# A change to a kernel

A Trainium2 kernel in raw Bass. Each change is traced through the code before it is run; then its result is given, and at the end why.

## The inputs

From the reference program:

~~~python
kernel_name = 'mk_early_fusion_d4_tok_img256_r4_585b4f'
~~~

The reference program's inputs, by name, type and shape:

~~~text
x: float32 [4, 1, 64, 64]
txt: float32 [4, 512, 64]
L0_tok_W: float32 [64, 64]
L0_tok_b: float32 [64]
L0_attn_qkv_w: float32 [64, 192]
L0_attn_qkv_b: float32 [192]
L0_attn_proj_w: float32 [64, 64]
L0_attn_proj_b: float32 [64]
L0_attn_ln1_g: float32 [64]
L0_attn_ln1_b: float32 [64]
L0_attn_w1: float32 [64, 256]
L0_attn_b1: float32 [256]
L0_attn_w2: float32 [256, 64]
L0_attn_b2: float32 [64]
L0_attn_ln2_g: float32 [64]
L0_attn_ln2_b: float32 [64]
L0_ffn_Wq_pk: float32 [64, 512]
L0_ffn_pk_keys: float32 [2, 64, 8, 32]
L0_ffn_Wq: float32 [64, 512]
L0_ffn_keys_table: float32 [32768, 64]
L0_ffn_values_table: float32 [32768, 64]
L0_ffn_Wo: float32 [512, 64]
L1_attn_u_w: float32 [192, 64]
L1_attn_u_b: float32 [192]
L1_attn_v_w: float32 [192, 64]
L1_attn_v_b: float32 [192]
L1_attn_o_w: float32 [64, 192]
L1_attn_o_b: float32 [64]
L1_attn_t_w: float32 [64, 64]
L1_attn_t_b: float32 [64]
L1_attn_pos_w: float32 [8, 1]
L1_attn_pos_b: float32 [8]
L1_attn_rpe_lw: float32 [3, 8, 8]
L1_attn_rpe_lb: float32 [3, 8]
L1_attn_out_w: float32 [192, 8]
L1_attn_out_b: float32 [192]
L1_ffn_ln1_w: float32 [64]
L1_ffn_ln2_w: float32 [64]
L1_ffn_wq: float32 [64, 64]
L1_ffn_wk: float32 [32, 64]
L1_ffn_wv: float32 [32, 64]
L1_ffn_wo: float32 [64, 64]
L1_ffn_router_w: float32 [8, 64]
L1_ffn_w1: float32 [8, 170, 64]
L1_ffn_w2: float32 [8, 64, 170]
L1_ffn_w3: float32 [8, 170, 64]
L2_attn_w_in: float32 [192, 64]
L2_attn_b_in: float32 [192]
L2_attn_w_out: float32 [64, 64]
L2_attn_b_out: float32 [64]
L2_attn_gate_w1: float32 [16, 64]
L2_attn_gate_b1: float32 [16]
L2_attn_gate_w2: float32 [1, 16]
L2_attn_gate_b2: float32 [1]
L2_ffn_w1s: float32 [255, 64]
L2_ffn_b1s: float32 [255]
L2_ffn_w2s: float32 [255, 64, 64]
L2_ffn_b2s: float32 [255, 64]
L3_attn_q_weight: float32 [64, 64]
L3_ffn_sW1: float32 [64, 64]
L3_ffn_sb1: float32 [64]
L3_ffn_sW2: float32 [64, 128]
L3_ffn_sb2: float32 [128]
L3_ffn_sW3: float32 [128, 64]
L3_ffn_sb3: float32 [64]
L3_ffn_eW1: float32 [4, 64, 128]
L3_ffn_eb1: float32 [4, 128]
L3_ffn_eW2: float32 [4, 128, 64]
L3_ffn_eb2: float32 [4, 64]
L3_ffn_eW3: float32 [4, 64, 64]
L3_ffn_eb3: float32 [4, 64]
L3_ffn_gW: float32 [64, 4]
L3_ffn_gb: float32 [4]
~~~

## The kernel

This version passes the check below. Parts that the changes do not touch are left out, as marked.

~~~python
from contextlib import ExitStack
import numpy as np
import concourse.bass as bass
from concourse import mybir
from concourse.alu_op_type import AluOpType as ALU
F32 = mybir.dt.float32
U32 = mybir.dt.uint32
BF16 = mybir.dt.bfloat16
ACT = mybir.ActivationFunctionType
AX = mybir.AxisListType
P = 128
B = 4
PATCHES = 64
TEXT = 512
SEQ = PATCHES + TEXT
D = 64
CH = 5
PAD = CH * P
TAIL = SEQ - 4 * P
T = B * CH
COLS = T * P
BANK = 512
GROUPS = COLS // BANK
LN_EPS = 1e-5
NEG = -1e30
class Steps:
    def __init__(self, engine, semaphore):
        self.engine, self.semaphore, self.before, self.count = engine, semaphore, 0, 0
# ... lines 29 to 35 left out
    def do(self, instruction):
        self.add(instruction)
        self.settle()
    def enter_loop(self, turn, per_turn):
        self.outside = self.before + self.count
        self.before, self.count, self.per_turn = turn * per_turn + self.outside, 0, per_turn
    def leave_loop(self, turns):
        assert self.count == self.per_turn, (self.count, self.per_turn)
        self.before, self.count = self.outside + turns * self.per_turn, 0
def wait_apart(engine, passed):
    engine.sem_inc(passed, 1)
class Stage:
# ... lines 48 to 61 left out
    def sb(self, name, shape, dtype=F32):
        return self.stack.enter_context(self.nc.sbuf_tensor(f"{self.name}_{name}", shape, dtype))
    def sem(self, name):
        s = self.nc.alloc_semaphore(f"{self.name}_{name}")
        self.sems.append(s)
        return s
# ... lines 68 to 73 left out
        def _(sp):
            for s in semaphores:
                sp.sem_inc(s, value)
# ... lines 77 to 85 left out
            def _(sp):
                for to, of in loads:
                    sp.dma_start(to, of).then_inc(landed, 16)
                sp.wait_ge(landed, 16 * len(loads))
# ... lines 90 to 95 left out
            def _(sp):
                for to, of in loads:
                    sp.dma_start(to, of).then_inc(self.landed, 16)
# ... lines 99 to 101 left out
            def _(sp):
                sp.wait_ge(self.landed, self.total)
# ... lines 104 to 133 left out
            def _(pe):
                pe.wait_ge(landed, 32)
                for b in range(B):
                    last = nc.tensor.matmul(core.psum[0:PATCHES, 0, b * D:(b + 1) * D],
                                            pixels[:, b * PATCHES:(b + 1) * PATCHES], weights[:, :],
                                            start=True, stop=True)
                last.then_inc(products, 1)
            @block.vector
            def _(dve):
                dve.wait_ge(products, 1)
                dve.wait_ge(ones_set, 4)
                nc.vector.tensor_copy(h_b[0:PATCHES, :, 0, :],
                                      core.psum[0:PATCHES, 0, 0:B * D].rearrange("p (b d) -> p b d", d=D)
                                      ).then_inc(copied, 1)
def norm_steps(nc, steps, dve, x, out, sq, stat, std_ready, var_ready, eps, use_mean=True, groups=None):
    width = x.shape[-1]
# ... lines 150 to 162 left out
        for lo in range(0, T, 4):
# ... lines 164 to 166 left out
def norm_stage(nc, core, name, src, eps=LN_EPS, use_mean=True, gain=None, shift=None, first=None,
               dst=None, turn=True):
# ... lines 169 to 171 left out
        stat = st.sb("stat", [P, 4, T])
        stat2 = st.sb("stat2", [P, 4, T])
        rows = st.sb("rows", [P, 2, D])
        vec, var, std, var2, std2, ready, turned, drained, landed = (
            st.sem(n) for n in ("vector_steps", "var_ready", "std_ready", "var2_ready", "std2_ready",
                                "dst_ready", "turned", "drained", "rows_landed"))
# ... lines 178 to 180 left out
            def _(sp):
                for k, v in enumerate(vecs):
                    sp.dma_start(rows[:, k, :], v.partition_broadcast(P)).then_inc(landed, 16)
# ... lines 184 to 217 left out
def turn_stage(nc, core, name, jobs, tiles=T):
    with Stage(nc, name) as st:
        turned, by_scalar, by_vector = st.sem("turned"), st.sem("drained_scalar"), st.sem("drained_vector")
# ... lines 221 to 233 left out
            def _(act):
                for n, ((dst, width, _), g) in enumerate(banks):
                    if n % 2 == 0:
                        act.wait_ge(turned, n + 1)
                        nc.scalar.activation(dst[0:width, g * BANK:g * BANK + full(g) * P], core.psum[0:width, n % 8, 0:full(g) * P],
                                             ACT.Copy).then_inc(by_scalar, 1)
            @block.vector
            def _(dve):
                for n, ((dst, width, _), g) in enumerate(banks):
                    if n % 2 == 1:
                        dve.wait_ge(turned, n + 1)
                        nc.vector.tensor_copy(dst[0:width, g * BANK:g * BANK + full(g) * P], core.psum[0:width, n % 8, 0:full(g) * P]
                                              ).then_inc(by_vector, 1)
def product_stage(nc, core, name, terms, width, use, engine="vector", tiles=T, loads=None):
# ... lines 248 to 270 left out
def wide_product_stage(nc, core, name, outputs, use, engine="scalar", loads=None):
# ... lines 272 to 308 left out
            def _(dve):
                dve.wait_ge(cast, 1)
                nc.vector.tensor_tensor(x, x, part1[:, :], ALU.subtract).then_inc(less, 1)
                dve.wait_ge(cast, 2)
                dve.wait_ge(less, 1)
                nc.vector.tensor_tensor(s13[D:P, :], x[D:P, :], part2[D:P, :], ALU.subtract)
# ... lines 315 to 319 left out
        first, less, second, third, moved = (st.sem(n) for n in ("first", "less", "second", "third", "moved"))
# ... lines 321 to 368 left out
        vec = st.sem("vector_steps")
        with nc.Block() as block:
            @block.vector
            def _(dve):
                steps = Steps(dve, vec)
                for out, a, b in sums:
                    steps.do(nc.vector.tensor_tensor(out, a, b, ALU.add))
# ... lines 376 to 378 left out
        qkv = st.sb("qkv", [P, T, 3 * D + 1])
        qk, v1 = qkv[:, :, 0:2 * D], qkv[:, :, 2 * D:3 * D + 1]
        sq = st.sb("sq", [P, T, 2 * D])
        stat = st.sb("stat", [P, 3, 2 * T])
# ... lines 383 to 393 left out
        projected, copied, copied_v, vec, act_steps, norm_ready, root_ready, feats, turned, drained, consts = (
            st.sem(n) for n in ("projected", "copied", "copied_by_vector", "vector_steps", "scalar_steps", "norm_ready",
                                "root_ready", "features_ready", "turned", "drained", "consts"))
        ps = core.psum
        with nc.Block() as block:
            @block.gpsimd
            def _(pool):
                nc.gpsimd.memset(qkv[:, :, 3 * D:3 * D + 1], 1.0).then_inc(consts, 1)
                nc.gpsimd.memset(upper[:, :], 1.0).then_inc(consts, 1)
                pool.wait_ge(consts, 2)
                nc.gpsimd.affine_select(out=upper[:, :], in_=upper[:, :], compare_op=ALU.is_ge, fill=0.0,
                                        base=0, pattern=[[1, P]], channel_multiplier=-1)
# ... lines 406 to 457 left out
        scored, scored_rest, kept, kept_rest, weighed, divided = (
            st.sem(n) for n in ("scored_diagonal", "scored_rest", "kept_diagonal", "kept_rest", "weighed", "divided"))
# ... lines 460 to 545 left out
def set_stage(nc, name, fills):
    with nc.Block() as block:
        @block.gpsimd
        def _(pool):
            for ap, value in fills:
                nc.gpsimd.memset(ap, value)
class CausalAttention:
# ... lines 553 to 555 left out
    def __init__(self, nc, core, st, d, scale, fetches=(2, 1), parts=None):
        self.nc, self.core, self.d, self.scale, self.fetches = nc, core, d, scale, fetches
        self.width = [P * (c + 1) for c in range(CH - 1)] + [SEQ]
# ... lines 559 to 561 left out
        self.parts, self.dq = parts, parts or d
# ... lines 563 to 568 left out
            self.ident16 = st.sb("ident16", [P, P], BF16)
# ... lines 570 to 572 left out
        self.mask = st.sb("mask", [P, 2 * PAD - P])
        self.probs = st.sb("probs", [P, sum(self.width)])
        self.pT = st.sb("pT", [P, 7 * P + CH * TAIL])
        self.stat = st.sb("stat", [P, 2, CH, 4])
# ... lines 577 to 584 left out
    def begin(self):
        nc, mask = self.nc, self.mask
        with nc.Block() as block:
            @block.sync
            def _(sp):
                for s in self.semaphores:
                    sp.sem_inc(s, self.BEGIN)
            if self.parts:
                @block.scalar
                def _(act):
                    nc.scalar.activation(self.ident16[:, :], self.core.ident[:, :], ACT.Copy)
            @block.gpsimd
            def _(pool):
                nc.gpsimd.memset(mask[:, :], 0.0).then_inc(self.set, 1)
                if self.fetches and not self.parts and self.k_at > self.dq:
                    nc.gpsimd.memset(self.qk1[:, :, :, :], 0.0)
                pool.wait_ge(self.set, 1)
                nc.gpsimd.affine_select(out=mask[:, :], in_=mask[:, :], compare_op=ALU.is_ge, fill=NEG,
                                        base=PAD - P, pattern=[[-1, 2 * PAD - P]], channel_multiplier=1)
    def pool_fetch(self, pool, n, u, q, k, v):
        nc = self.nc
        pool.wait_ge(self.turned, self.BEGIN + 2 * n - 2)
        nc.gpsimd.tensor_copy(self.qk1[:, u, :, 0:self.dq], q).then_inc(self.fetched[u], 1)
        nc.gpsimd.tensor_copy(self.qk1[:, u, :, self.k_at:self.k_at + self.dq], k).then_inc(self.fetched[u], 1)
        pool.wait_ge(self.weighed, self.BEGIN + CH * n - CH)
        nc.gpsimd.tensor_copy(self.v1[:, u, :, :], v).then_inc(self.v_fetched[u], 1)
    def pe_turn(self, pe, m, u, tail):
        nc, ps = self.nc, self.core.psum
# ... lines 613 to 630 left out
        nc, ps = self.nc, self.core.psum
        lo, hi = (BANK, SEQ) if tail else (0, BANK)
        dve.wait_ge(self.turned, self.BEGIN + 2 * n + (2 if tail else 1))
        for part, to in enumerate((self.qT, self.kT)):
# ... lines 635 to 640 left out
        nc, ps, w, r = self.nc, self.core.psum, self.width[c], self.rows[c]
# ... lines 642 to 646 left out
        last = nc.tensor.matmul(ps[0:r, bank, 0:min(w, BANK)], q, self.kT[:, u, 0:min(w, BANK)], start=True, stop=True)
# ... lines 648 to 651 left out
        nc, ps = self.nc, self.core.psum
# ... lines 653 to 661 left out
        nc, ps, d, r, n = self.nc, self.core.psum, self.d, self.rows[c], 2 * m + u
# ... lines 663 to 672 left out
    def pe_start(self, pe, m, u):
        for tail in (False, True):
            self.pe_turn(pe, m, u, tail)
        self.pe_score(pe, 2 * m + u, u, 0)
        self.pe_score(pe, 2 * m + u, u, 1)
    def pe_head(self, pe, m, u, more):
# ... lines 679 to 692 left out
    def act_head(self, act, n, u):
        nc, ps, stat = self.nc, self.core.psum, self.stat
        def copy(c):
            act.wait_ge(self.p_turned, self.BEGIN + CH * n + c + 1)
            act.wait_ge(self.weighed, self.BEGIN + CH * n + (-2, -1, 1, 2, 0)[c])
# ... lines 698 to 706 left out
        for c in range(CH):
            r, w = self.rows[c], self.width[c]
            act.wait_ge(self.peaked, self.BEGIN + CH * n + c + 1)
            nc.scalar.activation(self.probs[0:r, self.prob_at[c]:self.prob_at[c] + w], self.probs[0:r, self.prob_at[c]:self.prob_at[c] + w], ACT.Exp, bias=stat[0:r, u, c, 1:2],
                                 scale=self.scale, accum_out=stat[0:r, u, c, 2:3]).then_inc(self.exped, 1)
# ... lines 712 to 714 left out
    def dve_norm(self, dve, steps, n, u, out_of):
        nc, ps, d = self.nc, self.core.psum, self.d
        parts = ((0, CH - 1, P), (CH - 1, CH, TAIL))
        dve.wait_ge(self.weighed, self.BEGIN + CH * n + CH)
        for lo, hi, r in parts:
            steps.add(nc.vector.reciprocal(self.stat[0:r, u, lo:hi, 3], self.stat[0:r, u, lo:hi, 2]))
        steps.settle()
        for lo, hi, r in parts:
            nc.vector.tensor_tensor(out_of(lo, hi, r), ps[0:r, 1, lo * d:hi * d].rearrange("p (c d) -> p c d", d=d),
                                    over(self.stat[0:r, u, lo:hi, 3], d), ALU.mult).then_inc(self.normed, 1)
    STEPS = CH + 2
    def dve_start(self, dve, n, u):
        for tail in (False, True):
            self.dve_turn(dve, n, u, tail)
    def dve_head(self, dve, steps, n, u, more, carry, out_of, out_before=None):
        nc, ps, stat = self.nc, self.core.psum, self.stat
        flat = ps[:, :, :].rearrange("p b n -> p (b n)")
        for c in range(CH):
            r, w, at = self.rows[c], self.width[c], self.SCORE_BANK[c] * BANK
            dve.wait_ge(self.scored, self.BEGIN + CH * n + c + 1)
            dve.wait_ge(self.p_turned, self.BEGIN + CH * n + c - CH + 1)
            wait_apart(dve, self.passed_dve)
            steps.do(nc.vector.tensor_tensor_reduce(
                self.probs[0:r, self.prob_at[c]:self.prob_at[c] + w], flat[0:r, at:at + w], self.mask[0:r, PAD - P - c * P:PAD - P - c * P + w],
                1.0, -3e38, ALU.add, ALU.max, stat[0:r, u, c, 0:1]))
            nc.vector.tensor_scalar(stat[0:r, u, c, 1:2], stat[0:r, u, c, 0:1], -self.scale, None, ALU.mult
                                    ).then_inc(self.peaked, 1)
            if c == 1 and carry:
                self.dve_norm(dve, steps, n - 1, 1 - u, out_before)
            if more and c in (1, 2):
# ... lines 745 to 800 stand in the diff
LOWEST = -3e38
PAIRS = HEADS // 2
TOKENS = B * SEQ
TILES = TOKENS // P
CHUNKS = KEYS // 2
GROUP_TILES = (2, 4, 4, 4, 4)
STRIPS = ((0, 1, 16), (1, 1, 8), (2, 1, 5), (3, 1, 4), (4, 1, 3), (5, 3, 2), (8, 8, 1))
PAIRED = sum(n * w for _, n, w in STRIPS)
STRIP_AT = [sum(n * w for _, n, w in STRIPS[:i]) for i in range(len(STRIPS))]
class RetrievedAttention(CausalAttention):
    def __init__(self, nc, core, st, w_q, kept):
        super().__init__(nc, core, st, D, 1.0, fetches=None)
        self.w_q, self.kept = w_q, kept
        self.kv = st.sb("kv", [P, 2, SEQ])
        self.kT = self.kv[:, :, :]
        self.qT = st.sb("qT_padded", [P, 2, SEQ])
    def begin(self):
        super().begin()
        set_stage(self.nc, "peer_q_padding", [(self.qT[D:P, :, :], 0.0)])
    def sp_fetch(self, sp, n):
        b, h = n // HEADS, n % HEADS
        if n >= 2:
            sp.wait_ge(self.scored, self.BEGIN + CH * (n - 1))
        sp.dma_start(self.kv[:, n % 2, :], self.kept[h, :, b * SEQ:(b + 1) * SEQ]).then_inc(self.fetched[n % 2], 16)
    def pe_turn(self, pe, m, u, tail):
        nc, ps, n = self.nc, self.core.psum, 2 * m + u
        b, h = n // HEADS, n % HEADS
        pe.wait_ge(self.fetched[u], 16 * (m + 1))
        pe.wait_ge(self.qk_copied, self.BEGIN + 4 * n + (1 if tail else 0))
        lo, hi = (BANK, SEQ) if tail else (0, BANK)
        last = nc.tensor.matmul(ps[0:D, 0, 0:hi - lo], self.w_q[:, h * D:(h + 1) * D],
                                self.core.xnT[:, b * PAD + lo:b * PAD + hi], start=True, stop=True)
# ... lines 833 to 836 left out
        last.then_inc(self.turned, 1)
    def dve_turn(self, dve, n, u, tail):
        nc, ps = self.nc, self.core.psum
        lo, hi = (BANK, SEQ) if tail else (0, BANK)
        dve.wait_ge(self.turned, self.BEGIN + 2 * n + (2 if tail else 1))
        nc.vector.tensor_scalar(self.qT[0:D, u, lo:hi], ps[0:D, 0, 0:hi - lo], 0.125, None, ALU.mult
                                ).then_inc(self.qk_copied, 1)
        if tail:
            dve.wait_ge(self.weighed, self.BEGIN + CH * (n - 1))
            nc.vector.tensor_copy(self.v1[:, u, 0:CH - 1, :], ps[:, 0, D:CH * D].rearrange("p (c d) -> p c d", d=D)
                                  ).then_inc(self.qk_copied, 1)
            nc.vector.tensor_copy(self.v1[0:TAIL, u, CH - 1, :], ps[0:TAIL, 0, CH * D:(CH + 1) * D]
                                  ).then_inc(self.qk_copied, 1)
    def pe_weigh(self, pe, m, u, c):
        nc, ps, d, r, n = self.nc, self.core.psum, self.d, self.rows[c], 2 * m + u
        if c == 0:
            pe.wait_ge(self.normed, self.BEGIN + 2 * n)
# ... lines 854 to 858 left out
        last.then_inc(self.weighed, 1)
def dense_rows_stage(nc, core, I, norm, kept):
    with Stage(nc, "pk") as at:
# ... lines 862 to 885 left out
        inverse = at.sb("inverse", [P, TOP])
# ... lines 887 to 890 left out
        parts = at.sb("parts", [P, 2, 3, BANK], BF16)
        left = at.sb("left", [P, BANK])
        E = at.sb("E", [P, 2, BANK])
# ... lines 894 to 904 left out
        ps = core.psum
# ... lines 906 to 918 left out
        width = lambda k: GROUP_TILES[jobs[k][0]] * P
        with nc.Block() as block:
# ... lines 921 to 969 left out
            def _(pe):
# ... lines 971 to 1006 left out
                def spread_chunk(n):
                    k, c = n // CHUNKS, n % CHUNKS
                    g, h = jobs[k]
                    N = width(k)
# ... lines 1011 to 1017 left out
                def weigh_chunk(n):
                    k, c = n // CHUNKS, n % CHUNKS
                    N = width(k)
# ... lines 1021 to 1258 left out
def retrieval_stage(nc, core, I, norm):
    with Stage(nc, "peer") as st:
# ... lines 1261 to 1263 left out
        kept = nc.dram_tensor("peer_kept", (HEADS, P, TOKENS), F32, kind="Internal").ap()
        dense_rows_stage(nc, core, I, norm, kept)
        loads.arrive()
        O = st.sb("O", [P, T, HEADS * D])
        o1 = st.sb("o1", [P, 2, HEADS * D])
        set_stage(nc, "peer_padding", [(O[TAIL:P, CH - 1::CH, :], 0.0)])
        A = RetrievedAttention(nc, core, st, w_q, kept)
        A.begin()
        o_turned, o_copied, o_projected, o_added, vec = (
            st.sem(n) for n in ("o_turned", "o_copied", "o_projected", "o_added", "vector_steps"))
        ps = core.psum
        TERMS = HEADS * D // P
        out_of = lambda b, h: (lambda lo, hi, r: O[0:r, b * CH + lo:b * CH + hi, h * D:(h + 1) * D])
        with nc.Block() as block:
            @block.sync
            def _(sp):
                for n in range(B * HEADS):
                    A.sp_fetch(sp, n)
# ... lines 1282 to 1310 left out
                def copy(b):
                    for t in range(b * CH, (b + 1) * CH):
                        act.wait_ge(o_turned, t + 1)
                        if t >= 2:
                            act.wait_ge(o_projected, t - 1)
                        nc.scalar.activation(o1[:, t % 2, :], ps[:, 6 + t % 2, :], ACT.Copy).then_inc(o_copied, 1)
# ... lines 1317 to 1346 left out
TOKEN_ROWS = [min(P, SEQ - P * c) for c in range(CH)]
def root_stage(nc, core, name, x, sq, stat, scale, eps, ones=None):
    with Stage(nc, name) as st:
        vec, squared, rooted = st.sem("vector_steps"), st.sem("squared"), st.sem("rooted")
# ... lines 1351 to 1361 left out
            def _(act):
                act.wait_ge(squared, 1)
                nc.scalar.activation(stat[:, 0, :], stat[:, 0, :], ACT.Sqrt).then_inc(rooted, 1)
# ... lines 1365 to 1367 left out
        stat = st.sb("stat", [P, 3, LAGS])
        act_in = st.sb("act_in", [RPE + 1, SPAN])
        made, squared, rooted, ready, vec, turned, turned_copied, copied, ones = (
            st.sem(n) for n in ("made", "squared", "rooted", "ready", "vector_steps", "turned", "turned_copied",
                                "copied", "ones"))
        ps, third = core.psum, SPAN // 3
# ... lines 1374 to 1377 left out
            def _(pool):
                nc.gpsimd.memset(act_in[:, :], 1.0).then_inc(ones, 1)
# ... lines 1380 to 1502 left out
                def _(dve):
                    steps = Steps(dve, vec)
                    for f in range(FCH):
                        dve.wait_ge(copied, f + 1)
                        if f:
                            dve.wait_ge(multiplied, f)
                        cross(dve, nc.vector, steps, f, y[:, f, 0, :, :], (0, 0, 1, 1), (t1, t2), ALU.subtract, multiplied)
# ... lines 1510 to 1518 left out
            inverted, gated = at.sem("inverted"), at.sem("gated")
# ... lines 1520 to 1564 left out
        def _(act):
            nc.scalar.activation(x, x, ACT.Silu)
def top_two_stage(nc, core, name, scores, weight, experts, renorm):
    E = experts
    with Stage(nc, name) as st:
        peak, total = st.sb("peak", [P, T]), st.sb("total", [P, T])
        above = st.sb("above", [P, T, E, E])
        same = st.sb("same", [P, T, E, E])
        before = st.sb("before", [P, E, E])
        rank = st.sb("rank", [P, T, E])
        vec, shifted, exped, consts = (st.sem(n) for n in ("vector_steps", "shifted", "exped", "consts"))
        with nc.Block() as block:
            @block.gpsimd
            def _(pool):
                nc.gpsimd.memset(before[:, :, :], 1.0).then_inc(consts, 1)
                pool.wait_ge(consts, 1)
                nc.gpsimd.affine_select(out=before[:, :, :], in_=before[:, :, :], compare_op=ALU.is_gt, fill=0.0,
                                        base=0, pattern=[[1, E], [-1, E]], channel_multiplier=0).then_inc(consts, 1)
            @block.scalar
            def _(act):
                act.wait_ge(shifted, 1)
                nc.scalar.activation(scores, scores, ACT.Exp).then_inc(exped, 1)
                if renorm == "softmax":
                    act.wait_ge(shifted, 2)
                    nc.scalar.activation(weight, weight, ACT.Exp).then_inc(exped, 1)
# ... lines 1590 to 1621 left out
Q_HEADS = 4
HD = D // Q_HEADS
# ... lines 1624 to 1626 left out
def gated_experts_stage(nc, core, I, weight, acc, x, loads_x):
    with Stage(nc, "moe") as st:
# ... lines 1629 to 1639 left out
        part = st.sb("part", [P, 2, 4, D])
# ... lines 1641 to 1644 left out
        ps = core.psum
        U = 2 * EXPERTS
        with nc.Block() as block:
# ... lines 1648 to 1674 left out
            def _(act):
                with act.Fori(0, GROUPS) as g:
                    for u in range(U):
                        act.wait_ge(raised, START + U * g + u + 1)
                        act.wait_ge(gated, START + U * g + max(u - 2, 0))
                        nc.scalar.activation(act1[:, u % 3, :], ps[0:HALF, u % 3, :], ACT.Silu).then_inc(activated, 1)
            @block.vector
            def _(dve):
                with dve.Fori(0, GROUPS) as g:
# ... lines 1684 to 1690 left out
                    for e in range(EXPERTS):
                        if e + 1 < EXPERTS:
                            gate(e + 1)
                        n = EXPERTS * g + e
                        dve.wait_ge(lowered, START + n + 1)
                        nc.vector.tensor_tensor(part[:, e % 2, :, :], ps[:, 6 + e % 2, 0:4 * D].rearrange("p (t d) -> p t d", d=D),
                                                over(weight[:, bass.ds(4 * g, 4), e], D), ALU.mult).then_inc(scaled, 1)
                        dve.wait_ge(scaled, START + n + 1)
                        dve.wait_ge(added, START + n)
# ... lines 1700 to 1706 stand in the diff
        cast, less = st.sem("cast"), st.sem("less")
        x = qkv[:, :, 0:2 * D]
        head = lambda a: a.rearrange("p t (h d) -> p t h d", h=Q_HEADS)
        def place(copy, to, column, k, which):
            copy(head(to[:, :, :])[:, :, :, column * HD:(column + 1) * HD], head(part[k][:, :, which * D:(which + 1) * D]))
        with nc.Block() as block:
            @block.scalar
            def _(act):
                copy = lambda to, of: nc.scalar.activation(to, of, ACT.Copy)
                copy(part[0][:, :, :], x).then_inc(cast, 1)
                act.wait_ge(cast, 1)
                for column in (0, 1):
                    place(copy, q_parts, column, 0, 0)
                act.wait_ge(less, 1)
                copy(part[1][:, :, :], rest[:, :, :]).then_inc(cast, 1)
                act.wait_ge(cast, 2)
                for column in (2, 3):
                    place(copy, q_parts, column, 1, 0)
# ... lines 1725 to 1730 stand in the diff
                    place(nc.gpsimd.tensor_copy, k_parts, column, 0, 1)
            @block.vector
            def _(dve):
                dve.wait_ge(cast, 1)
                nc.vector.tensor_tensor(rest[:, :, :], x, part[0][:, :, :], ALU.subtract).then_inc(less, 1)
                dve.wait_ge(cast, 2)
                dve.wait_ge(less, 1)
                nc.vector.tensor_tensor(part[2][:, :, :], rest[:, :, :], part[1][:, :, :], ALU.subtract).then_inc(less, 1)
                place(nc.vector.tensor_copy, k_parts, 3, 1, 1)
                dve.wait_ge(less, 2)
                place(nc.vector.tensor_copy, q_parts, 5, 2, 0)
                place(nc.vector.tensor_copy, k_parts, 4, 2, 1)
def rotary_experts_stage(nc, core, I, norm):
    with Stage(nc, "rot") as st:
        spare = st.sb("spare", [P, T, D])
        with Stage(nc, "rot_attn") as at:
            width = 5 * D
            w_in = at.sb("w_in", [P, width])
            w_out = at.sb("w_out", [P, D])
            cos, sin = at.sb("cos", [P, CH, HD]), at.sb("sin", [P, CH, HD])
            qkv = at.sb("qkv", [P, T, width])
            yT = at.sb("yT", [P, COLS])
# ... lines 1753 to 1755 left out
            norm()
            norm_stage(nc, core, "rot_rms1", core.xn, eps=1e-6, use_mean=False, gain=I["rms1_w"], dst=spare)
            product_stage(nc, core, "rot_qkv", [(lambda t: core.xnT[:, t * P:(t + 1) * P], w_in[:, :])], width,
                          lambda t0, t1, made: nc.scalar.activation(qkv[:, t0:t1, :], made, ACT.Copy), engine="scalar", loads=loads)
            with Stage(nc, "rope") as rt:
                vec = rt.sem("vector_steps")
                with nc.Block() as block:
                    @block.vector
                    def _(dve):
                        steps = Steps(dve, vec)
                        parts = [(lo, table) for lo, table in ((0, cos), (2 * D, sin))]
                        view = lambda b, lo: qkv[:, b * CH:(b + 1) * CH, lo:lo + 2 * D].rearrange("p c (h d) -> p c h d", d=HD)
                        for b in range(B):
                            for lo, table in parts:
                                steps.add(nc.vector.tensor_tensor(
                                    view(b, lo), view(b, lo),
# ... lines 1772 to 1783 stand in the diff
        w_r = st.sb("w_r", [P, EXPERTS])
        loads = Loads(nc, st, "landed", [(w_r[:, :], I["router"])])
        norm_stage(nc, core, "rot_rms2", core.xn, eps=1e-6, use_mean=False, gain=I["rms2_w"], dst=spare)
        loads.arrive()
        x = st.sb("x_twice", [P, COLS])
        loads_x = Loads(nc, st, "x_landed", [(x[half * D:(half + 1) * D, :], core.xnT[0:D, :]) for half in range(2)])
# ... lines 1790 to 1794 left out
KEEP = SEQ // 10
SLOT = 64
S_HEADS = 8
S_HD = D // S_HEADS
def sparse_attention_stage(nc, core, I, norm):
    with Stage(nc, "sparse") as st:
        w_qkv, w_g1, w_g2, w_o = (st.sb(n, s) for n, s in (
            ("w_qkv", [P, 3 * D]), ("w_g1", [P, 16]), ("w_g2", [P, 1]), ("w_o", [P, D])))
        qkv = st.sb("qkv", [P, T, 3 * D])
# ... lines 1804 to 1808 left out
        earlier = st.sb("earlier", [P, 2 * PAD - P])
# ... lines 1810 to 1822 left out
        consts = st.sem("consts")
        with nc.Block() as block:
            @block.gpsimd
            def _(pool):
# ... lines 1827 to 1837 left out
                steps.do(nc.gpsimd.affine_select(out=earlier[:, :], in_=earlier[:, :], compare_op=ALU.is_gt, fill=0.0,
                                                 base=PAD - P, pattern=[[-1, 2 * PAD - P]], channel_multiplier=1))
                steps.do(nc.gpsimd.affine_select(out=k_mask[:, :], in_=k_mask[:, :], compare_op=ALU.is_ge, fill=0.0,
                                                 base=0, pattern=[[-S_HD, S_HEADS]], channel_multiplier=1))
                steps.do(nc.gpsimd.affine_select(out=k_mask[:, :], in_=k_mask[:, :], compare_op=ALU.is_ge, fill=0.0,
                                                 base=S_HD - 1, pattern=[[S_HD, S_HEADS]], channel_multiplier=-1))
# ... lines 1844 to 1848 left out
        product_stage(nc, core, "sparse_g2", [(lambda t: gT[:, t * P:(t + 1) * P], w_g2[:, :])], 1,
                      lambda t0, t1, made: nc.scalar.activation(imp[:, t0:t1], made.rearrange("p t w -> p (t w)"), ACT.Sigmoid),
                      engine="scalar")
        ps = core.psum
        vec, dg, spread, rowed, picked, made, done = (
            st.sem(n) for n in ("vector_steps", "diag_ready", "spread", "rowed", "picked", "made", "done"))
# ... lines 1855 to 1874 left out
            def _(act):
                for g in range(GROUPS):
                    act.wait_ge(spread, g + 1)
                    nc.scalar.activation(row[:, g * BANK:(g + 1) * BANK], ps[:, g, :], ACT.Copy).then_inc(rowed, 1)
# ... lines 1879 to 1918 left out
            pT = at.sb("pT", [P, 2, 4, P])
            stat = at.sb("stat", [P, CH, 3, S_HEADS])
# ... lines 1921 to 1971 left out
                    def copy(b, c):
                        act.wait_ge(turned, BEGIN + CH * b + c + 1)
                        act.wait_ge(weighed, BEGIN + CH * b + of_two[c])
                        nc.scalar.activation(pT[:, c % 2, :, :], ps[:, 3 + c % 2, :].rearrange("p (k n) -> p k n", n=P), ACT.Copy
                                             ).then_inc(copied, 1)
# ... lines 1977 to 2002 left out
                    def norm(b, c):
                        dve.wait_ge(exped, BEGIN + CH * b + c + 1)
                        steps.do(nc.vector.tensor_reduce(stat[:, c, 1, :], real(probs[:, c]), AX.X, ALU.add))
                        steps.do(nc.vector.reciprocal(stat[:, c, 2, :], stat[:, c, 1, :]))
                        nc.vector.tensor_tensor(real(probs[:, c]), real(probs[:, c]), over(stat[:, c, 2, :], KEEP), ALU.mult
                                                ).then_inc(normed, 1)
# ... lines 2009 to 2020 left out
CHUNK = BANK // D
LEVELS = DEPTH + 1 - 3
PAIR = 2 * CH - 1
# ... lines 2024 to 2075 left out
                def _(act):
                    act.wait_ge(absed, 1)
                    nc.scalar.activation(logit[:, :, :], logit[:, :, :], ACT.Abs).then_inc(gelu, 1)
                    act.wait_ge(gelu, 1)
                    nc.scalar.activation(logit[:, :, :], logit[:, :, :], ACT.Gelu).then_inc(gelu, 1)
# ... lines 2081 to 2291 left out
def relu_experts_stage(nc, core, I, norm):
    with Stage(nc, "mlp") as st:
        E = R_EXPERTS
# ... lines 2295 to 2316 left out
        N = E + 1
# ... lines 2318 to 2405 left out
            def _(sp):
                for b in range(B):
                    sp.dma_start(out[b, 0:4 * P, :].rearrange("(c p) d -> p c d", p=P), h_b[:, b, 0:4, :]).then_inc(stored, 16)
                    sp.dma_start(out[b, 4 * P:SEQ, :], h_b[0:TAIL, b, 4, :]).then_inc(stored, 16)
                sp.wait_ge(stored, 16 * 2 * B)
# ... lines 2411 to 2526 left out
~~~

## The check

Each version is built for the chip and then run in the instruction-level simulator with its race detector on. The run must end, and the outputs must be finite and agree with the reference within bounds. A version can fail by a data race, a semaphore race, a deadlock, NaN or inf, wrong values, a read of memory that it has not written, or a refusal by the build. The simulator fills memory that was never written with NaN and refuses most reads of bytes that still belong to an earlier tile.

## Change 1, to the kernel above

~~~diff
--- before.py
+++ after.py
@@ -745,56 +745,6 @@
                 self.dve_turn(dve, n + 1, 1 - u, c == 2)
         if not more:
             self.dve_norm(dve, steps, n, u, out_of)
-def causal_attention_stage(nc, core, name, sources, out, heads, d, scale, parts=None):
-    with Stage(nc, name) as st:
-        A = CausalAttention(nc, core, st, d, scale, parts=parts)
-        widths = (A.dq, A.dq, d)
-        vec = st.sem("vector_steps")
-        A.begin()
-        pairs = heads // 2
-        views = lambda b, h: [of[:, bass.ds(b * CH, CH), bass.ds(h * stride + start, w)]
-                              for (of, stride, start), w in zip(sources, widths)]
-        out_of = lambda b, h: (lambda lo, hi, r: out[0:r, bass.ds(b * CH + lo, hi - lo), bass.ds(h * d, d)])
-        def walk(engine, pair):
-            def sequence(b, first=False, last=False):
-                for j in range(pairs):
-                    pair(b, j, first and j == 0, last and j == pairs - 1)
-            sequence(0, first=True)
-            with engine.Fori(1, B - 1) as b:
-                sequence(b)
-            sequence(B - 1, last=True)
-        with nc.Block() as block:
-            @block.gpsimd
-            def _(pool):
-                with pool.Fori(0, B) as b:
-                    with pool.Fori(0, pairs) as j:
-                        for u in range(2):
-                            A.pool_fetch(pool, b * heads + j * 2 + u, u, *views(b, j * 2 + u))
-            @block.tensor
-            def _(pe):
-                A.pe_start(pe, 0, 0)
-                with pe.Fori(0, B * pairs - 1) as m:
-                    for u in range(2):
-                        A.pe_head(pe, m, u, True)
-                for u in range(2):
-                    A.pe_head(pe, B * pairs - 1, u, u == 0)
-            @block.scalar
-            def _(act):
-                with act.Fori(0, B * pairs) as m:
-                    for u in range(2):
-                        A.act_head(act, 2 * m + u, u)
-            @block.vector
-            def _(dve):
-                steps = Steps(dve, vec)
-                def pair(b, j, first, last):
-                    n, h = b * heads + j * 2, j * 2
-                    steps.before, steps.count = A.STEPS * n - (0 if first else 2), 0
-                    if first:
-                        A.dve_start(dve, n, 0)
-                    before = None if first else out_of(b, h - 1) if h else out_of(b - 1, heads - 1)
-                    A.dve_head(dve, steps, n, 0, True, not first, out_of(b, h), before)
-                    A.dve_head(dve, steps, n + 1, 1, not last, True, out_of(b, h + 1), out_of(b, h))
-                walk(dve, pair)
 KEYS = 64
 HEADS = 8
 TOP = 16
@@ -1700,7 +1650,265 @@
                         nc.vector.tensor_tensor(acc[:, bass.ds(4 * g, 4), :], acc[:, bass.ds(4 * g, 4), :],
                                                 part[:, e % 2, :, :], ALU.add).then_inc(added, 1)
 PARTS = 6 * HD
-def stack_parts_stage(nc, qkv, q_parts, k_parts):
+Q_STRIDE = P
+LEAD = SEQ - BANK
+def causal_masks(nc, pool, steps, mask, turned_mask):
+    steps.do(nc.gpsimd.memset(mask[:, :], 0.0))
+    steps.do(nc.gpsimd.affine_select(out=mask[:, :], in_=mask[:, :], compare_op=ALU.is_ge, fill=NEG,
+                                     base=PAD - P, pattern=[[-1, 2 * PAD - P]], channel_multiplier=1))
+    twin, corner = turned_mask[:, 0:LEAD], turned_mask[:, LEAD:LEAD + P]
+    steps.do(nc.gpsimd.memset(turned_mask[:, :], 0.0))
+    steps.do(nc.gpsimd.affine_select(out=corner, in_=corner, compare_op=ALU.is_ge, fill=NEG,
+                                     base=0, pattern=[[1, P]], channel_multiplier=-1))
+    steps.do(nc.gpsimd.affine_select(out=twin, in_=twin, compare_op=ALU.is_ge, fill=NEG,
+                                     base=0, pattern=[[1, LEAD]], channel_multiplier=-1))
+    steps.do(nc.gpsimd.affine_select(out=twin, in_=twin, compare_op=ALU.is_ge, fill=0.0,
+                                     base=LEAD - 1, pattern=[[0, LEAD]], channel_multiplier=-1))
+    steps.do(nc.gpsimd.affine_select(out=twin, in_=twin, compare_op=ALU.is_ge, fill=NEG,
+                                     base=LEAD, pattern=[[1, LEAD]], channel_multiplier=-1))
+def turned_scores(bank_of, k, q, mask16):
+    corner = mask16[:, LEAD:LEAD + P]
+    tri = lambda to: (to, None, corner)
+    a, b, c = bank_of
+    return (
+        ((a[:, :], k[:, 0:P], q[:, LEAD:SEQ]),
+         (a[:, 0:P - LEAD], None, mask16[:, LEAD + LEAD:LEAD + P])),
+        ((b[0:LEAD, 0:LEAD], k[:, 0:LEAD], q[:, 0:LEAD]),
+         (b[LEAD:P, 0:LEAD], k[:, BANK:SEQ], q[:, BANK:SEQ]),
+         (b[:, 0:LEAD], None, mask16[:, 0:LEAD]),
+         (b[:, LEAD:BANK], k[:, P:2 * P], q[:, P:SEQ]),
+         tri(b[:, LEAD:LEAD + P])),
+        ((c[:, 0:SEQ - 2 * P], k[:, 2 * P:3 * P], q[:, 2 * P:SEQ]),
+         tri(c[:, 0:P]),
+         (c[:, SEQ - 2 * P:BANK], k[:, 3 * P:4 * P], q[:, 3 * P:SEQ]),
+         tri(c[:, SEQ - 2 * P:SEQ - P])))
+def weighed_parts(v, p):
+    return ((slice(0, BANK), v[:, 0, :], p[:, 0, :]),
+            (slice(P - LEAD, BANK), v[:, 1, :], p[:, 1, LEAD:BANK]),
+            (slice(2 * P - LEAD, BANK), v[:, 2, :], p[:, 2, 0:SEQ - 2 * P]),
+            (slice(3 * P - LEAD, BANK), v[:, 3, :], p[:, 2, SEQ - 2 * P:BANK]),
+            (slice(4 * P - LEAD, BANK), v[LEAD:P, 4, :], p[LEAD:P, 1, 0:LEAD]))
+SCORE_ORDER = (4, 3, 2, 1, 0)
+SCORE_BANKS = (6, 6, 7, 6, 7)
+SCORE_FREE = (0, 1, 1, 2, 3)
+def rotary_attention_stage(nc, core, q_parts, k_parts, qkv, yT):
+    heads = B * Q_HEADS
+    scale = HD ** -0.5
+    with Stage(nc, "rot_soft") as st:
+        ident16 = st.sb("ident16", [P, P], BF16)
+        mask = st.sb("mask", [P, 2 * PAD - P])
+        turned_mask = st.sb("turned_mask", [P, LEAD + P])
+        mask16 = st.sb("mask16", [P, LEAD + P], BF16)
+        qk = st.sb("qk", [P, 4, 2, SEQ], BF16)
+        v = st.sb("v", [P, 2, Q_HEADS, CH, P])
+        masked = st.sb("masked", [P, SEQ])
+        stat = st.sb("stat", [P, 2, CH])
+        pT = st.sb("pT", [P, 2, 3, BANK])
+        inverse = st.sb("inverse", [D, SEQ])
+        lead = st.sb("lead", [P, LEAD])
+        (consts, masks_set, mask_cast, stat_set, v_set, v_copied, turned, qk_copied, scored, peaked, pieced, peaks_turned,
+         peaks_copied, st_made, exped, weighed, inverted, normed, vec) = (
+            st.sem(n) for n in ("consts", "masks_set", "mask_cast", "stat_set", "v_set", "v_copied", "turned", "qk_copied",
+                                "scored", "peaked", "pieced", "peaks_turned", "peaks_copied", "st_made", "exped", "weighed",
+                                "inverted", "normed", "vector_steps"))
+        ps = core.psum
+        flat = ps[:, :, :].rearrange("p b n -> p (b n)")
+        both = ps[:, 0, :].bitcast(BF16)
+        extra = ps[:, 2, :].bitcast(BF16)
+        LEADS = 4 * D
+        width = [P * (c + 1) for c in range(CH - 1)] + [SEQ]
+        V_COPIES = 2 * Q_HEADS
+        part = lambda of, t, h: of[:, t, h * Q_STRIDE:(h + 1) * Q_STRIDE]
+        def fill_v(pool, b):
+            column = lambda h: (slice(h * HD, (h + 1) * HD), slice(4 * D + h * HD, 4 * D + (h + 1) * HD))
+            for h in range(Q_HEADS):
+                at, of = column(h)
+                nc.gpsimd.tensor_copy(v[:, b % 2, h, 0:CH - 1, at], qkv[:, b * CH:(b + 1) * CH - 1, of]).then_inc(v_copied, 1)
+            pool.wait_ge(v_copied, V_COPIES * b + Q_HEADS)
+            for h in range(Q_HEADS):
+                at, of = column(h)
+                nc.gpsimd.tensor_copy(v[LEAD:P, b % 2, h, CH - 1, at], qkv[0:TAIL, (b + 1) * CH - 1, of]).then_inc(v_copied, 1)
+            pool.wait_ge(v_copied, V_COPIES * (b + 1))
+        with nc.Block() as block:
+            @block.gpsimd
+            def _(pool):
+                steps = Steps(pool, consts)
+                causal_masks(nc, pool, steps, mask, turned_mask)
+                pool.sem_inc(masks_set, 1)
+                for u in range(2):
+                    nc.gpsimd.memset(v[:, u, :, :, 0:D], 0.0).then_inc(v_set, 1)
+                    nc.gpsimd.memset(v[:, u, :, :, D:P], 0.0).then_inc(v_set, 1)
+                    pool.wait_ge(v_set, 2 + u * (2 + Q_HEADS))
+                    for h in range(Q_HEADS):
+                        nc.gpsimd.memset(v[:, u, h, :, D + h * HD:D + (h + 1) * HD], 1.0).then_inc(v_set, 1)
+                    pool.wait_ge(v_set, (u + 1) * (2 + Q_HEADS))
+                    fill_v(pool, u)
+                for b in range(2, B):
+                    pool.wait_ge(weighed, Q_HEADS * (b - 1))
+                    fill_v(pool, b)
+            @block.tensor
+            def _(pe):
+                def turn(n):
+                    b, h = divmod(n, Q_HEADS)
+                    if n >= 1:
+                        pe.wait_ge(qk_copied, 2 * n)
+                    for c in range(CH - 1):
+                        for k, of in enumerate((q_parts, k_parts)):
+                            nc.tensor.transpose(both[:, k * BANK + c * P:k * BANK + (c + 1) * P], part(of, b * CH + c, h), ident16[:, :])
+                    for k, of in enumerate((q_parts, k_parts)):
+                        last = nc.tensor.transpose(extra[:, k * TAIL:(k + 1) * TAIL],
+                                                   part(of, b * CH + CH - 1, h)[0:TAIL], ident16[0:TAIL, 0:TAIL])
+                    last.then_inc(turned, 1)
+                def score(n, j):
+                    c = SCORE_ORDER[j]
+                    w, r = width[c], TOKEN_ROWS[c]
+                    q, k = qk[:, n % 4, 0, c * P:c * P + r], qk[:, n % 4, 1, :]
+                    if j == 0:
+                        pe.wait_ge(qk_copied, 2 * n + 2)
+                    if n >= 1 or j >= 1:
+                        pe.wait_ge(peaked, CH * n + SCORE_FREE[j])
+                    last = nc.tensor.matmul(ps[0:r, SCORE_BANKS[j], 0:min(w, BANK)], q, k[:, 0:min(w, BANK)], start=True, stop=True)
+                    if w > BANK:
+                        last = nc.tensor.matmul(ps[0:r, SCORE_BANKS[j] + 1, 0:w - BANK], q, k[:, BANK:w], start=True, stop=True)
+                    last.then_inc(scored, 1)
+                def turn_peaks(n):
+                    b, h = divmod(n, Q_HEADS)
+                    pe.wait_ge(pieced, n + 1)
+                    pe.wait_ge(qk_copied, 2 * min(n + 2, heads))
+                    for c in range(CH):
+                        r = TOKEN_ROWS[c]
+                        last = nc.tensor.transpose(both[:, c * P:c * P + r], part(q_parts, b * CH + c, h)[0:r],
+                                                   ident16[0:r, 0:r])
+                    last.then_inc(peaks_turned, 1)
+                def score_turned(n):
+                    pe.wait_ge(peaks_copied, n + 1)
+                    for i, group in enumerate(turned_scores([ps[:, 3 + g, :] for g in range(3)], qk[:, n % 4, 1, :], qk[:, n % 4, 0, :], mask16)):
+                        if n >= 1:
+                            pe.wait_ge(exped, 3 * n - 2 + i)
+                        for to, k, q in group:
+                            last = nc.tensor.matmul(to, ident16[:, :] if k is None else k, q, start=k is not None, stop=k is None)
+                        last.then_inc(st_made, 1)
+                def weigh(n, some):
+                    b, h = divmod(n, Q_HEADS)
+                    parts = weighed_parts(v[:, b % 2, h, :, :], pT[:, n % 2, :, :])
+                    for i in some:
+                        pe.wait_ge(exped, 3 * n + (1, 2, 3, 3, 2)[i])
+                        if i == 0:
+                            pe.wait_ge(v_copied, V_COPIES * (b + 1))
+                            if h == 0 and b:
+                                pe.wait_ge(normed, 2 * b)
+                        cols, lhsT, rhs = parts[i]
+                        last = nc.tensor.matmul(ps[:, 1, cols], lhsT, rhs, start=(h == 0 and i == 0), stop=(h == Q_HEADS - 1 and i == 4))
+                        if i == 0:
+                            pe.wait_ge(exped, 3 * n + 2)
+                            pe.wait_ge(qk_copied, 2 * min(n + 3, heads))
+                            nc.tensor.matmul(ps[:, 2, LEADS + h * LEAD:LEADS + (h + 1) * LEAD], v[0:LEAD, b % 2, h, 0, :],
+                                             pT[0:LEAD, n % 2, 1, 0:LEAD], start=True, stop=True)
+                    if 4 in some:
+                        last.then_inc(weighed, 1)
+                pe.wait_ge(mask_cast, 2)
+                turn(0)
+                turn(1)
+                for j in range(CH):
+                    score(0, j)
+                for n in range(heads):
+                    more = n + 1 < heads
+                    if n:
+                        weigh(n - 1, (0,))
+                    if more:
+                        score(n + 1, 0)
+                    turn_peaks(n)
+                    if n:
+                        weigh(n - 1, (1,))
+                    if more:
+                        score(n + 1, 1)
+                        score(n + 1, 2)
+                    score_turned(n)
+                    if n + 2 < heads:
+                        turn(n + 2)
+                    if more:
+                        score(n + 1, 3)
+                    if n:
+                        weigh(n - 1, (2, 3, 4))
+                    if more:
+                        score(n + 1, 4)
+                weigh(heads - 1, (0, 1, 2, 3, 4))
+            @block.scalar
+            def _(act):
+                def copy(n):
+                    act.wait_ge(turned, n + 1)
+                    if n >= 4:
+                        act.wait_ge(st_made, 3 * (n - 3))
+                    nc.scalar.activation(qk[:, n % 4, :, 0:BANK], both[:, :].rearrange("p (k n) -> p k n", k=2), ACT.Copy
+                                         ).then_inc(qk_copied, 1)
+                    nc.scalar.activation(qk[:, n % 4, :, BANK:SEQ], extra[:, 0:2 * TAIL].rearrange("p (k n) -> p k n", k=2), ACT.Copy
+                                         ).then_inc(qk_copied, 1)
+                nc.scalar.activation(ident16[:, :], core.ident[:, :], ACT.Copy).then_inc(mask_cast, 1)
+                act.wait_ge(masks_set, 1)
+                nc.scalar.activation(mask16[:, :], turned_mask[:, :], ACT.Copy).then_inc(mask_cast, 1)
+                copy(0)
+                copy(1)
+                for n in range(heads):
+                    for i in range(3):
+                        act.wait_ge(st_made, 3 * n + i + 1)
+                        if n >= 2:
+                            act.wait_ge(weighed, n - 1)
+                        nc.scalar.activation(pT[:, n % 2, i, :], ps[:, 3 + i, :], ACT.Exp, scale=scale).then_inc(exped, 1)
+                    if n + 2 < heads:
+                        copy(n + 2)
+            @block.vector
+            def _(dve):
+                steps = Steps(dve, vec)
+                def peak(n, j):
+                    c = SCORE_ORDER[j]
+                    w, r, at = width[c], TOKEN_ROWS[c], SCORE_BANKS[j] * BANK
+                    dve.wait_ge(scored, CH * n + j + 1)
+                    if n >= 1 or j >= 1:
+                        dve.wait_ge(peaked, CH * n + j)
+                    nc.vector.tensor_tensor_reduce(
+                        masked[0:r, 0:w], flat[0:r, at:at + w], mask[0:r, PAD - P - c * P:PAD - P - c * P + w],
+                        1.0, -3e38, ALU.add, ALU.max, stat[0:r, n % 2, c:c + 1]).then_inc(peaked, 1)
+                def piece(n):
+                    b, h = divmod(n, Q_HEADS)
+                    column = lambda k: q_parts[:, b * CH:(b + 1) * CH, h * Q_STRIDE + PARTS + k]
+                    dve.wait_ge(peaked, CH * (n + 1))
+                    steps.do(nc.vector.tensor_scalar(column(0), stat[:, n % 2, :], -1.0, None, ALU.mult))
+                    nc.vector.scalar_tensor_tensor(column(1), stat[:, n % 2, :], -1.0, column(0), ALU.mult, ALU.subtract).then_inc(pieced, 1)
+                def copy_peaks(n):
+                    dve.wait_ge(peaks_turned, n + 1)
+                    nc.vector.tensor_copy(qk[PARTS:P, n % 4, 0, :], both[PARTS:P, 0:SEQ]).then_inc(peaks_copied, 1)
+                def norm(b):
+                    dve.wait_ge(weighed, Q_HEADS * (b + 1))
+                    dve.wait_ge(qk_copied, 2 * min(Q_HEADS * (b + 1) + 3, heads))
+                    if b:
+                        dve.wait_ge(normed, 2 * b)
+                    nc.vector.reciprocal(inverse[:, LEAD:SEQ], ps[D:P, 1, :]).then_inc(inverted, 1)
+                    steps.do(nc.vector.tensor_reduce(lead[:, :], ps[:, 2, LEADS:BANK].rearrange("p (h n) -> p n h", h=Q_HEADS), AX.X, ALU.add))
+                    nc.vector.reciprocal(inverse[:, 0:LEAD], lead[D:P, :]).then_inc(inverted, 1)
+                    dve.wait_ge(inverted, 2 * (b + 1))
+                    nc.vector.tensor_tensor(yT[0:D, b * PAD + LEAD:b * PAD + SEQ], ps[0:D, 1, :], inverse[:, LEAD:SEQ], ALU.mult
+                                            ).then_inc(normed, 1)
+                    nc.vector.tensor_tensor(yT[0:D, b * PAD:b * PAD + LEAD], lead[0:D, :], inverse[:, 0:LEAD], ALU.mult
+                                            ).then_inc(normed, 1)
+                nc.vector.memset(stat[:, :, :], 0.0).then_inc(stat_set, 1)
+                dve.wait_ge(stat_set, 1)
+                dve.wait_ge(masks_set, 1)
+                for j in range(CH):
+                    peak(0, j)
+                piece(0)
+                for n in range(heads):
+                    more = n + 1 < heads
+                    if more:
+                        peak(n + 1, 0)
+                    copy_peaks(n)
+                    if more:
+                        for j in range(1, CH):
+                            peak(n + 1, j)
+                        piece(n + 1)
+                    if n and n % Q_HEADS == 0:
+                        norm(n // Q_HEADS - 1)
+                norm(B - 1)
+def stack_parts_stage(nc, qkv, q_parts, k_parts, yT):
     with Stage(nc, "parts") as st:
         part = [st.sb(f"part{k}", [P, T, 2 * D], BF16) for k in range(3)]
         rest = st.sb("rest", [P, T, 2 * D])
@@ -1725,6 +1933,9 @@
                 place(copy, k_parts, 1, 1, 1)
             @block.gpsimd
             def _(pool):
+                nc.gpsimd.memset(head(q_parts[:, :, :])[:, :, :, PARTS:Q_STRIDE], 0.0)
+                nc.gpsimd.memset(head(k_parts[:, :, :])[:, :, :, PARTS:Q_STRIDE], 1.0)
+                nc.gpsimd.memset(yT[:, :], 0.0)
                 pool.wait_ge(cast, 1)
                 place(nc.gpsimd.tensor_copy, q_parts, 4, 0, 0)
                 for column in (0, 2, 5):
@@ -1772,12 +1983,9 @@
                                     table[:, :, :].unsqueeze(2).to_broadcast([P, CH, 2 * Q_HEADS, HD]), ALU.mult))
                         steps.settle()
                         steps.do(nc.vector.tensor_tensor(qkv[:, :, 0:2 * D], qkv[:, :, 0:2 * D], qkv[:, :, 2 * D:4 * D], ALU.add))
-            q_parts, k_parts = (at.sb(n, [P, T, Q_HEADS * PARTS], BF16) for n in ("q_parts", "k_parts"))
-            stack_parts_stage(nc, qkv, q_parts, k_parts)
-            causal_attention_stage(nc, core, "rot_soft", [(q_parts, PARTS, 0), (k_parts, PARTS, 0), (qkv, HD, 4 * D)], qkv,
-                                   Q_HEADS, HD, HD ** -0.5, parts=PARTS)
-            set_stage(nc, "rot_padding", [(yT[D:P, :], 1.0)])
-            turn_stage(nc, core, "rot_turn", [(yT, D, lambda t: qkv[:, t, 0:D])])
+            q_parts, k_parts = (at.sb(n, [P, T, Q_HEADS * Q_STRIDE], BF16) for n in ("q_parts", "k_parts"))
+            stack_parts_stage(nc, qkv, q_parts, k_parts, yT)
+            rotary_attention_stage(nc, core, q_parts, k_parts, qkv, yT)
             product_stage(nc, core, "rot_proj", [(lambda t: yT[:, t * P:(t + 1) * P], w_out[:, :])], D,
                           lambda t0, t1, made: nc.vector.tensor_tensor(core.xn[:, t0:t1, :], core.xn[:, t0:t1, :], made, ALU.add))
         router, weight = st.sb("router", [P, T, EXPERTS]), st.sb("weight", [P, T, EXPERTS])
~~~

### Trace

1. The hunks in order.
 - `causal_attention_stage` is removed with its loops.
 - `Q_STRIDE`, `LEAD` = 64, `causal_masks`, `turned_scores`, `weighed_parts` and the `SCORE_*` tuples are added.
 - `rotary_attention_stage` is added. It uses bank 0 (`both`), bank 1 (weighed), bank 2 (`extra` and leads), banks 3-5 (turned scores), banks 6-7 (scores), 19 semaphores, and slots `qk` 4, `v` 2, `pT` 2, `stat` 2.
 - `stack_parts_stage` gains three Pool memsets, `yT` among them.
 - The call site gets stride 128. The `yT[D:P]` fill of 1.0 and the turn stage go.

2. Does the removed function leave a dangling use? The printed `RetrievedAttention` needs only the class, and the one printed caller is replaced. Other callers would be in unprinted lines.

3. Are the masks right? For `twin`, the first select keeps j-p>=0, so rows 64..127 become NEG. The second (63-p>=0, fill 0.0) resets those rows. The third (64+j-p>=0) masks only rows 64 and up. `corner` is key p <= query j. `mask16[:, 128:192]` is corner columns 64..127, which matches bank 3 starting at query 64. The geometry holds.

4. Are all bytes of banks 3-5 written before Exp reads them whole? Bank 3 gets 512 columns. Bank 4 gets 0:64 in two partition halves and 64:512 from `q[:, 128:576]`, 448 wide. Bank 5 gets 320+192. Every column is covered.

5. Do the accumulate flags survive? In bank 4 the starts on partitions 0:64 and 64:128 clear different quadrants, and the mask with start False then adds to both. The start on `b[:, LEAD:BANK]` clears bits but not data, as the Trainium skill's PSUM page states, and columns 0:64 are already complete. Its `tri` adds to set bits. Bank 1 starts once, at h==0, i==0, over all 512 columns; the next 19 matmuls add. The widths 512, 448, 320, 192, 64 match `weighed_parts`. Lead matmuls in bank 2 are single writes, so bit clears there cost nothing.

6. Scores in banks 6-7. j=0 (w=576) uses both banks and waits for 5n. j=1 and j=2 wait for 5n+1, j=3 on bank 6 for 5n+2, j=4 on bank 7 for 5n+3. Each number is the peak that last read that bank. At n=0, j=0 there is no earlier reader.

7. Bank 0. `turn(n)` waits for `qk_copied` 2n. `turn_peaks(n)` waits for 2·min(n+2,16); at n=0 that is 4, both copies. `turn(n+2)` follows `score_turned(n)`, which waited for `peaks_copied` n+1, so the DVE read is over. No two engines meet there.

8. Bank 2 is the suspicious one: `extra`, leads and norm. The lead of `weigh(n)` is issued in loop n+1, after `turn(n+2)`, and waits for 2·min(n+3,16), so ACT has left. Take `norm(0)`: it waits for `weighed` 4 and `qk_copied` 14, heads 0..6. `turn(6)` is in PE loop 4 ahead of `weigh(3,(2,3,4))`; `turn(7)` is in loop 5 behind `weigh(4,(0,))`, which waits for `normed` 2. For b=3 the wait caps at 32. No overlap with PE or ACT.

9. Can this deadlock? PE loop 4: `weigh(3,(0,))`, `score(5,0)` (needs peaked 25, made by DVE loop 3), `turn_peaks(4)`, then `score_turned(4)` needs `copy_peaks(4)`. DVE loop 4: `peak(5,0)`, `copy_peaks(4)`, `peak(5,1..4)`, `piece(5)`, `norm(0)`. The last score, `score(5,4)`, comes at the end of PE loop 4 and waits for peaked 28, from `peak(5,2)`. ACT loop 4 exponentiates and does `copy(6)`. PE loop 5 then finds normed 2. In the first trips, `turn(1)` waits for 2, which ACT gives with `copy(0)`. Last trip: `more` is false and `weigh(15, ...)` needs exped 48. Progress holds.

10. Slots. `copy(4)` waits for `st_made` 3, head 0 finished. `pT` at n=2 waits for weighed 1. `fill_v(2)` waits for weighed 4, batch 0 done; PE's `v_copied` 8(b+1) matches two groups of four. `v_set` waits 2, 6, 8, 12 match its increments. `stat[n%2]` is reused only after `pieced` has gone through PE and returned in `peaks_turned`. `masked` is ordered by `peaked`. `inverse` and `lead` are ordered by normed 2b.

11. Who writes rows 96:128 of `qk`? Pool sets q columns 96:128 to 0.0 and k columns to 1.0, so the first scores are unchanged. `piece(n)` follows peaked 5(n+1), hence after `turn(n)` and `score(n)`; it writes -max and its residual in bf16. `copy_peaks` then replaces 32 rows starting at 96. The Exp argument is scale times score minus max. Rows 64:128 of `stat` for tile 4 come from the memset, so nothing unwritten is read.

12. Operands. `v[LEAD:P]` and `p[LEAD:P]` both start at partition 64. DVE reads `ps[D:P, 1, :]` and writes partition 0; the two-input SBUF ops start both inputs in one quadrant. Pool copies `qkv[0:TAIL]` into `v[LEAD:P]`, shifting partitions by 64; the Trainium skill does not forbid differing starts explicitly. Pool touches no PSUM. Every matmul output stays in a bank.

13. Space: the new stage is about 52 KB per partition (`v` 20480, `pT` 12288, `qk` 9216, `mask` 4608, and small ones), the parts 40960, `qkv` and `yT` 35840. With the visible rest this is far under 208 KiB.

14. `yT[D:P]` goes from 1.0 to 0.0. Does `w_out` carry a bias there? Its load is in left-out lines. If its rows D:P are zero, both fills agree; if they hold a bias, values change. The printed lines do not decide. Rows 0:D of padding columns become zero, finite and harmless.

15. The riskiest new access is the norm's read of bank 2 beside the transposes and leads; it is closed by `dve.wait_ge(qk_copied, 2 * min(Q_HEADS * (b + 1) + 3, heads))` together with `pe.wait_ge(normed, 2 * b)`. The remaining doubts are the hidden rows of `w_out` and Pool's shifted copy. The forecast is a pass.

Verdict before the run: it passes the check (chance of passing: 82 in 100).

### Result

The version passed the check.

## Why change 1 passed

A near version failed with a data race:

~~~text
RaceCondition: Serialization hazard (Pool instruction with Q7 core 4 writing SBUF partitions 64-79 then Pool instruction with Q7 core 0 writing SBUF partitions 64-79): the earlier instruction is Pool instruction #117 and engine Pool is only synchronized with Pool instructions through #116 when the current instruction issues; two Q7 cores both reading, or both writing, the same 16 SBUF partitions at the same time can corrupt data and hang the Pool engine (seen on trn2 hardware). Make the Pool engine wait for the earlier instruction's completion before it issues the current one.
Earlier instruction:
[cut]
~~~

From that version to this one (the hunks that bear on the fault; 6 others are left out):

~~~diff
--- before.py
+++ after.py
@@ -1715,14 +1716,18 @@
         both = ps[:, 0, :].bitcast(BF16)
         extra = ps[:, 2, :].bitcast(BF16)
-        TAILS, PEAKS = 2 * D, 4 * D
+        LEADS = 4 * D
         width = [P * (c + 1) for c in range(CH - 1)] + [SEQ]
         V_COPIES = 2 * Q_HEADS
         part = lambda of, t, h: of[:, t, h * Q_STRIDE:(h + 1) * Q_STRIDE]
         def fill_v(pool, b):
+            column = lambda h: (slice(h * HD, (h + 1) * HD), slice(4 * D + h * HD, 4 * D + (h + 1) * HD))
             for h in range(Q_HEADS):
-                at = slice(h * HD, (h + 1) * HD)
-                of = slice(4 * D + h * HD, 4 * D + (h + 1) * HD)
+                at, of = column(h)
                 nc.gpsimd.tensor_copy(v[:, b % 2, h, 0:CH - 1, at], qkv[:, b * CH:(b + 1) * CH - 1, of]).then_inc(v_copied, 1)
+            pool.wait_ge(v_copied, V_COPIES * b + Q_HEADS)
+            for h in range(Q_HEADS):
+                at, of = column(h)
                 nc.gpsimd.tensor_copy(v[LEAD:P, b % 2, h, CH - 1, at], qkv[0:TAIL, (b + 1) * CH - 1, of]).then_inc(v_copied, 1)
+            pool.wait_ge(v_copied, V_COPIES * (b + 1))
         with nc.Block() as block:
             @block.gpsimd
~~~

The fragile place is `fill_v`. Its first copies write `v[:, b % 2, h, 0:CH - 1, at]` from partition 0, so Q7 core 4 writes partitions 64-79. Its second copies write `v[LEAD:P, b % 2, h, CH - 1, at]` from partition 64, so core 0 writes those same partitions. The columns of `v` differ, but the message's rule looks at cores and 16-partition groups: Pool must wait for the earlier completion. The GPSIMD page agrees that consecutive Pool instructions are no barrier between cores.

The near version issued both copies inside one `for h` loop with no wait. Its message reports exactly core 4, then core 0, writing partitions 64-79. The pair is likely such a full copy followed by the tail copy; the instructions themselves are cut off.

This version splits the loop. `pool.wait_ge(v_copied, V_COPIES * b + Q_HEADS)` waits for 4, 12, 20, 28 before the tail copies. `pool.wait_ge(v_copied, V_COPIES * (b + 1))` waits for 8, 16, 24, 32 before the next memset or fill from partition 0. Within a group all starts are equal, so each core meets only its own partitions. The earlier memsets start at 0 and are closed by the `v_set` waits.

On a chip. No chip run of this version is shown, and a pass in the simulator leaves that open.

The trace in hindsight. The forecast was right, but the trace never reached the risk the near run exposes. Step 10 counted the PE's wait on `v_copied` as 8(b+1) and did not ask what Pool's own waits on `v_copied` protect. Step 12 noticed the 64-partition shift and left it as a doubt about legality; core ownership was not examined. Step 15 ranked the bank 2 read first and kept the shifted copy as a remaining doubt, which the pass settles for the simulator. Step 14 rested on the left-out `w_out` load; the pass shows only that the outputs stay within bounds with the 0.0 fill. Step 2 rested on left-out callers, and the run shows no missing name.

To carry over. When consecutive Pool instructions write at different start partitions, map each one's cores from its own start, and look for a Pool wait on the earlier completion wherever two cores meet on the same 16 partitions, even if the columns differ.
